# A change to a kernel

A Trainium2 kernel in raw Bass. Each change is traced through the code before it is run; then its result is given, and at the end why.

## The inputs

The reference program's inputs, by name, type and shape:

~~~text
x: float32 [4, 1024, 256]
ctx_1024: float32 [4, 77, 256]
L0_ffn_gate_w: float32 [16, 256]
L0_ffn_gate_b: float32 [16]
L0_ffn_We1: float32 [16, 256, 128]
L0_ffn_be1: float32 [16, 128]
L0_ffn_We2: float32 [16, 128, 256]
L0_ffn_be2: float32 [16, 256]
L0_ffn_We3: float32 [16, 256, 128]
L0_ffn_be3: float32 [16, 128]
L0_ffn_ws1: float32 [256, 256]
L0_ffn_bs1: float32 [256]
L0_ffn_ws2: float32 [256, 256]
L0_ffn_bs2: float32 [256]
L0_ffn_ws3: float32 [256, 256]
L0_ffn_bs3: float32 [256]
~~~

## The kernel

This version passes the check below. Parts that the changes do not touch are left out, as marked.

~~~python
import concourse.bass as bass
from concourse import mybir
ALU = mybir.AluOpType
ACT = mybir.ActivationFunctionType
AX = mybir.AxisListType
F32 = mybir.dt.float32
BF16 = mybir.dt.bfloat16
I32 = mybir.dt.int32
P = 128
QUAD = 32
B, S, D = 4, 1024, 256
CTX = 77
KC = D // P
CH = S // QUAD
LANES = 16
CW = S // LANES
# ... lines 17 to 25 stand in the diff
TILES = B * S // P
TOK = B * S
E = 16
G = 4
I = 128
MS = 2
SLOT_TILES = (2 * TOK + E * (P - 1)) // P
SPARE_TILES = 16
RG = TOK + P
ROW = D + 2
# ... lines 36 to 41 stand in the diff
EPS = 1e-5
ROUND = 1.5 * 2.0 ** 23
GT = 8
LAG = 2
# ... lines 46 to 48 left out
def build(nc, x, ctx, gate_w, gate_b, we1, be1, we2, be2, we3, be3, ws1, bs1, ws2, bs2, ws3, bs3, out):
# ... lines 50 to 53 left out
    def sem(name):
        return nc.alloc_semaphore(name)
    cost_skew = nc.dram_tensor("cost_skew", (2 * P * RUN + 4 * LANES * CH,), F32, kind="Internal").ap()
    mask_skew = nc.dram_tensor("mask_skew", (P, 2, NT + LANES, CH), BF16, kind="Internal").ap()
    slot_rows = nc.dram_tensor("slot_rows", (E * RG + SPARE_TILES * P, ROW), F32, kind="Internal").ap()
    results = nc.dram_tensor("results", (DUMP, D), F32, kind="Internal").ap()
    top = [(nc.sbuf_base + 63) // 64 * 64]
    def size(shape, dt):
        n = 2 if dt is BF16 else 4
        for k in shape[1:]:
            n *= k
        return (n + 31) // 32 * 32
    def place(name, shape, dt=F32, at=None):
        cursor = top if at is None else at
        off = cursor[0]
        cursor[0] = off + size(shape, dt)
        assert cursor[0] <= nc.sbuf_usable_end, (name, cursor[0])
        return nc.alloc_sbuf_tensor_at(name, shape, dt, offset=off)
# ... lines 72 to 85 left out
    xk = place("xk", [P, TILES, XW])
    w13_at = top[0]
    w13 = place("w13", [P, KC, E, WD])
    w2_at = top[0]
    w2 = place("w2", [P, E, WD])
    cost = place("cost", [P, CTX, CH], at=[w2_at])
# ... lines 92 to 96 left out
    gwT = place("gwT", [P, KC, E])
    gb = place("gb", [P, E])
    fill = place("fill", [P, ROW])
    before = place("before", [P, P], BF16)
# ... lines 101 to 108 left out
    landed = place("landed", [P, 8], I32)
    fill_row = place("fill_row", [P, E], I32)
    idx = place("idx", [P, 8], I32)
    low_e = place("low_e", [P, G, G])
# ... lines 113 to 125 stand in the diff
    F = place("F", [P, NT, W])
    v_at = top[0]
    V = place("V", [P, NT + 1, W], BF16)
    A = place("A", [P, NT + 1, W], BF16)
# ... lines 130 to 147 stand in the diff
    bs2b = place("bs2b", [P, D], at=cursor)
    minus = place("minus", [P, P], BF16, at=cursor)
    bs2_part = place("bs2_part", [P, 2, D], BF16, at=cursor)
    meet = place("meet", [P, 2 * CW + 1], at=cursor)
    met = place("met", [P, 2 * CW + 1], at=cursor)
    carry = place("carry", [P, 1], at=cursor)
    cand = place("cand", [P, W], at=cursor)
    hit = place("hit", [P, W], at=cursor)
# ... lines 156 to 161 left out
    past = place("past", [P, W + 1], at=cursor)
    step1 = place("step1", [P, W], at=cursor)
    seed = place("seed", [P, W], at=cursor)
    seeds = place("seeds", [P, W], at=cursor)
    side = place("side", [P, 1], at=cursor)
    side_in = place("side_in", [P, 1], at=cursor)
    assert cursor[0] <= r_at
    zeros = place("zeros", [P, 2 * LANES * CH], at=[m_at])
    ctx_sq = place("ctx_sq", [P, KC, B, CTX], at=[m_at + 4096])
    gw = place("gw", [E, D], at=[m_at + 8192])
    mask = place("mask", [P, 2, NT, CH], BF16, at=[r_at])
# ... lines 173 to 207 left out
    assert cursor[0] <= front_end, (cursor[0], front_end)
# ... lines 209 to 214 left out
    assert cursor[0] <= prev_at
    cursor = [cursor[0]]
    back = [place(f"back{g}", [P, 4, 2, D], at=cursor) for g in range(2)]
    assert cursor[0] <= prev_at
    back += [place("back2", [P, 4, 2, D], at=[low]), place("back3", [P, 4, 2, D], at=[r_at])]
    assert low + size([P, 4, 2, D], F32) <= r_at
# ... lines 221 to 223 left out
    psD = [ps(f"psD{h}", [P, 4, P]) for h in range(2)]
    psC = [ps(f"psC{i}", [P, 512]) for i in range(2)]
    psA = [psC[c][:, 0:B * CTX] for c in range(KC)]
    psM = psD[1][:, :, :].rearrange("p a b -> p (a b)")[:, 0:B * CTX]
# ... lines 228 to 234 stand in the diff
    psB = psC[1][:, 0:D]
    psX = [psD[h][:, 0:2, :].rearrange("p a b -> p (a b)") for h in range(2)]
    psH = [psT[0][h][:, 0:2, :].rearrange("p a b -> p (a b)") for h in range(2)] + [psC[h][:, 0:2 * P] for h in range(2)]
    psY = [psT[1][h][:, 0:2, :].rearrange("p a b -> p (a b)") for h in range(2)]
    psZ = [[psT[1][j][:, :, :].rearrange("p a b -> p (a b)") for j in range(2)], [psC[j][:, :] for j in range(2)]]
# ... lines 240 to 242 left out
    def gather_bank(T):
        return ((psC[0], psC[1], spare)[T % 3] if T < GT else psC[T % 2])[:, 0:XW]
    def turned_bank(g, j):
        bank = psT[g % 2][j][0:KR, :, :].rearrange("p a b -> p (a b)").bitcast(BF16)
# ... lines 247 to 256 left out
    def load_expert(eng, regs, i, c):
        eng.reg_load(regs[c % 8], etab[0:1, bass.ds(8 * i + c, 1)])
# ... lines 259 to 263 left out
    def pipeline(eng, step):
        for c in range(-2, 15):
            step(0, c)
        with eng.Fori(1, LOOPS + 1) as i:
            for c in range(7, 15):
                step(i, c)
        for c in range(8 * LOOPS + 15, SLOT_TILES + 3):
# ... lines 271 to 279 stand in the diff
    const_ready = sem("const_ready")
    pool_step = sem("pool_step")
    dve_step = sem("dve_step")
    var_ready = sem("var_ready")
# ... lines 284 to 291 left out
    ctx_turned = sem("ctx_turned")
    ctxT_ready = sem("ctxT_ready")
# ... lines 294 to 313 left out
    parts_ready = sem("parts_ready")
# ... lines 315 to 339 left out
    mean_step = sem("mean_step")
    x_mean_step = sem("x_mean_step")
# ... lines 342 to 352 left out
    ctx_gate_read = sem("ctx_gate_read")
# ... lines 354 to 380 left out
    split_step = sem("split_step")
# ... lines 382 to 392 left out
        at = PAD + b * (QUAD * RUN - PAD) + CH * lo
        dst = bass.AP(tensor=cost_skew.tensor, offset=at, ap=[[RUN, QUAD], [HALF + 2 * PAD * b, 2], [1, (hi - lo) * CH]])
        return dst
    def raw_in(h, lo, hi):
        n = (hi - lo) * CH
        dst = raw[h:P:2, :, lo:hi, :].rearrange("p s t k -> p s (t k)")
        if h == 0:
            src = bass.AP(tensor=cost_skew.tensor, offset=PAD + lo * CH, ap=[[2 * RUN - CH, P // 2], [RUN, 2], [1, n]])
        else:
            src = bass.AP(tensor=cost_skew.tensor, offset=PAD + HALF + RUN + (lo - LANES + 1) * CH,
                          ap=[[2 * RUN + CH, P // 2], [-RUN, 2], [1, n]])
        return dst, src
    def mask_rows(b, h, lo, hi):
        dst = maskU[QUAD * b:QUAD * b + QUAD, BACK * h + lo:BACK * h + hi, :].rearrange("p i k -> p (i k)")
        n = (hi - lo) * CH
        if h == 0:
            src = bass.AP(tensor=mask_skew.tensor, offset=QUAD * b * 2 * SEG + lo * CH,
                          ap=[[4 * SEG + CH, LANES], [SEG, 2], [1, n]])
        else:
            src = bass.AP(tensor=mask_skew.tensor, offset=(QUAD * b + 1) * 2 * SEG + SEG + (lo + LANES - 1) * CH,
                          ap=[[4 * SEG - CH, LANES], [-SEG, 2], [1, n]])
        return dst, src
    def bands(t, part):
        lo, hi = PARTS[part]
        if hi == NT:
            return bass.AP(tensor=t, offset=lo * CH, ap=[[CTX * CH, P], [0, 1], [1, (CTX - 2 * lo) * CH]])
        return bass.AP(tensor=t, offset=lo * CH, ap=[[CTX * CH, P], [(CTX - hi - lo) * CH, 2], [1, (hi - lo) * CH]])
    with nc.Block() as block:
        @block.sync
        def _(sp):
# ... lines 423 to 432 stand in the diff
                dst = bass.AP(tensor=cost_skew.tensor, offset=b * (QUAD * RUN - PAD),
                              ap=[[RUN, QUAD], [HALF + 2 * PAD * b, 2], [1, PAD]])
                sp.dma_start(dst, zeros[QUAD * b:QUAD * b + QUAD, :].rearrange("p (h n) -> p h n", h=2)
                             ).then_inc(pads_zeroed, 16)
            sp.dma_start(mask_skew[:, :, NT:NT + LANES, :].rearrange("p s t k -> p s (t k)"),
                         zeros[:, 0:PAD].bitcast(BF16).rearrange("p (s n) -> p s n", s=2)).then_inc(pads_zeroed, 16)
            sp.wait_ge(pads_zeroed, 16 * (B + 1))
            for part, (lo, hi) in enumerate(PARTS):
                sp.wait_ge(cost_ready[part], 1)
                for b in range(B):
                    sp.dma_start(ends_out(b, lo, hi),
                                 ends[QUAD * b:QUAD * b + QUAD, :, lo:hi, :].rearrange("p h t k -> p h (t k)")
                                 ).then_inc(cost_out, 16)
                sp.wait_ge(cost_out, 16 * B * (part + 1))
                for h in range(2):
                    sp.dma_start(*raw_in(h, lo, hi)).then_inc(cost_in[part], 16)
# ... lines 449 to 466 left out
            for n in range(SPARE_TILES):
                sp.dma_start(slot_rows[E * RG + n * P:E * RG + (n + 1) * P, :], fill[:, :]).then_inc(spare_filled, 16)
            for part, lo in enumerate(MASK_CUTS):
                hi = NT if part == 0 else MASK_CUTS[part - 1]
                sp.wait_ge(mask_ready, part + 1)
                sp.dma_start(mask_skew[:, :, lo:hi, :].rearrange("p s t k -> p s (t k)"),
                             mask[:, :, lo:hi, :].rearrange("p s t k -> p s (t k)")).then_inc(mask_out, 16)
# ... lines 474 to 481 left out
            for e in range(E):
                sp.reg_load(sp_row[e % 4], fill_row[0:1, e:e + 1])
                at = sp.snap(sp_row[e % 4], min_val=e * RG, max_val=e * RG + TOK)
                sp.dma_start(slot_rows[bass.ds(at, P), :], fill[:, :]).then_inc(filled, 16)
            sp.wait_ge(h_ready, 2 * 4)
            sp.dma_start(b2[:, :, 0:D], be2.partition_broadcast(P)).then_inc(biases_loaded, 16)
            def load_slots(i, u):
                sp.reg_load(sp_row[u % 4], rowtab[0:1, bass.ds(8 * i + u, 1)])
                at = sp.snap(sp_row[u % 4], min_val=0, max_val=E * RG + (SPARE_TILES - 1) * P)
                sp.dma_start(xs[:, u, :], slot_rows[bass.ds(at, P), :]).then_inc(xs_loaded[u], 16)
# ... lines 492 to 520 left out
            for g in range(7):
                sp.wait_ge(combined, g + 1)
                sp.dma_start(out_rows[:, 4 * g:4 * g + 4, :], xk[:, 4 * g:4 * g + 4, 0:D]).then_inc(out_done, 16)
            for j in range(2):
                sp.wait_ge(z_used, 2 * 7 + j + 1)
                sp.dma_start(out_rows[:, 28 + 2 * j:30 + 2 * j, :], xk[:, 28 + 2 * j:30 + 2 * j, 0:D]).then_inc(out_done, 16)
# ... lines 527 to 530 left out
        def _(pool):
# ... lines 532 to 538 left out
            pool.affine_select(out=ident[:, :], in_=ident[:, :], compare_op=ALU.not_equal, fill=1.0, base=0,
                               pattern=[[-1, P]], channel_multiplier=1).then_inc(const_ready, 1)
# ... lines 541 to 545 left out
            pool.affine_select(out=before[:, :], in_=before[:, :], compare_op=ALU.is_gt, fill=0.0, base=0,
                               pattern=[[1, P]], channel_multiplier=-1).then_inc(const_ready, 1)
            pool.affine_select(out=low_e[:, :, :], in_=low_e[:, :, :], compare_op=ALU.is_gt, fill=0.0, base=0,
                               pattern=[[1, G], [-1, G]], channel_multiplier=0).then_inc(const_ready, 1)
            pool.iota(rev_e[:, :], [[-1, E]], base=E, channel_multiplier=0,
                      allow_small_or_imprecise_dtypes=True).then_inc(const_ready, 1)
            pool.iota(lanes[:, :], [[-1, 8]], base=7, channel_multiplier=0,
                      allow_small_or_imprecise_dtypes=True).then_inc(const_ready, 1)
            pool.iota(first_row[:, :], [[RG, E]], base=0, channel_multiplier=0,
                      allow_small_or_imprecise_dtypes=True).then_inc(const_ready, 1)
            for n, (lo, each) in enumerate(((0, TOK // (P // 2)), (P // 2, P // (P // 2)))):
                pool.wait_ge(const_ready, 7 + n)
                pool.iota(base_e[lo:lo + P // 2, :], [[each, E]], base=0, channel_multiplier=0,
                          allow_small_or_imprecise_dtypes=True).then_inc(const_ready, 1)
            pool.wait_ge(const_ready, 9)
            pool.iota(ids[:, :], [[2, TILES]], base=0, channel_multiplier=2 * TILES,
                      allow_small_or_imprecise_dtypes=True).then_inc(const_ready, 1)
            pool.iota(ramp[:, :], [[1, QUAD]], base=0, channel_multiplier=0,
                      allow_small_or_imprecise_dtypes=True).then_inc(ramp_ready, 1)
# ... lines 565 to 597 stand in the diff
            pool.wait_ge(cst_ready, len(PARTS))
            pool.memset(maskU[:, NT:BACK, :], 0.0).then_inc(mask_padded, 1)
            pool.wait_ge(mask_turned, 4)
            pool.iota(tile_no[:, :], [[1, SLOT_TILES]], base=0, channel_multiplier=0,
                      allow_small_or_imprecise_dtypes=True).then_inc(tables_ready, 1)
            pool.wait_ge(tables_ready, 1)
            pool.iota(tile_row[:, :], [[P, SLOT_TILES]], base=0, channel_multiplier=1,
# ... lines 605 to 644 left out
        def _(act):
            act.dma_start(gw[:, :], gate_w).then_inc(weights_loaded, 16)
            act.preload_act_table_set("natural_log_exp_and_others")
            act.wait_ge(ctx_turned, 1)
            for c in range(KC):
                act.activation(ctxT[:, c, :, :].rearrange("p b i -> p (b i)"), psA[c], ACT.Copy,
                               scale=2.0).then_inc(ctxT_ready, 1)
# ... lines 652 to 654 left out
            def copy_turned(n):
# ... lines 656 to 658 left out
                for c in range(KC):
                    ins = act.activation(xT[:, n % 2, c, :, :], psT[n % 2][c][:, :, :], ACT.Copy)
                ins.then_inc(xT_act, 1)
            def inverse_std(h):
# ... lines 663 to 666 left out
                act.activation(sm[:, 1, s], sm[:, 3, s], ACT.Exp, scale=-0.5).then_inc(std_ready, 1)
            def scaled(n):
                act.wait_ge(dist_ready, n + 1)
                act.wait_ge(norm_ready, n // 4 + 1)
                for k in range(4 * n, 4 * n + 4):
                    ins = act.activation(cost[:, :, k], psD[n % 2][:, k % 4, 0:CTX], ACT.Identity,
                                         scale=sm[:, 1, k:k + 1], bias=sm[:, 9, k:k + 1])
                ins.then_inc(dist_act, 1)
            copy_turned(0)
            act.wait_ge(gate_turned, 1)
            act.activation(gwT[:, :, :], psW, ACT.Copy).then_inc(gate_ready, 1)
            copy_turned(1)
            act.wait_ge(aa_spread, 1)
            act.activation(aa_row[:, :], psS, ACT.Copy).then_inc(row_ready, 1)
# ... lines 681 to 688 left out
            for part in range(len(PARTS)):
# ... lines 690 to 696 left out
                act.activation(r, r, ACT.Exp, scale=-0.5).then_inc(inverted, 1)
            def skewed(part):
                lo, hi = PARTS[part]
                act.wait_ge(cost_in[part], 32)
                act.activation(cst[:, lo:hi, 1:W].rearrange("p t (s k) -> p t s k", s=2),
                               raw[:, :, lo:hi, :].rearrange("p s t k -> p t s k"), ACT.Copy).then_inc(cst_ready, 1)
            def turned_rows(n):
                act.wait_ge(nat_turned, n + 1)
                if n >= 2:
                    act.wait_ge(x_gated, n - 1)
# ... lines 707 to 734 stand in the diff
            act.activation(bs2_rows[0:1, :], bs2b[0:1, :], ACT.Copy)
            act.activation(bs2_part[:, 0, :], bs2b[:, :], ACT.Copy).then_inc(bs2_step, 1)
            act.wait_ge(bs2_left, 1)
            act.activation(bs2_rows[QUAD:QUAD + 1, :], psB[QUAD:QUAD + 1, :], ACT.Copy)
            act.activation(bs2_part[:, 1, :], psB, ACT.Copy).then_inc(bs2_step, 1)
            act.wait_ge(bs2_left, 2)
            act.activation(bs2_rows[2 * QUAD:2 * QUAD + 1, :], psB[2 * QUAD:2 * QUAD + 1, :],
                           ACT.Copy).then_inc(bs2_split, 1)
            act.wait_ge(mask_out, 16 * len(MASK_CUTS))
            for b in range(B):
                act.dma_start(*mask_rows(b, 1, *MASK_READS[-1])).then_inc(mask_in_act, 16)
            def mask_turns(g):
                act.wait_ge(mask_turned, g + 1)
                act.activation(maskT[:, GT * g + 4:GT * g + 8, :].rearrange("i t p -> i (t p)"),
                               turned_bank(g, 1), ACT.Copy).then_inc(maskT_act, 1)
            mask_turns(0)
            act.wait_ge(const_ready, CONSTS)
            act.activation(stage[:, :, D:D + 1], ids[:, :].unsqueeze(2), ACT.Copy).then_inc(ids_staged, 1)
            def turned2(n):
                act.wait_ge(x2_turned, n + 1)
                lo = n % 2 * 2 * P
                act.activation(x2T[:, n // 2, :, lo:lo + 2 * P],
                               psD[0][:, :, :].rearrange("p (c u) t -> p c (u t)", c=KC),
                               ACT.Copy).then_inc(x2T_ready, 1)
# ... lines 759 to 770 left out
            def squares(*Ts):
                for T in Ts:
# ... lines 773 to 777 left out
                    act.activation(square[:, T % 2, :], xk[:, T, 0:D], ACT.Square, bias=xk[:, T, XM:XW],
                                   accum_out=sm[:, 2, T:T + 1]).then_inc(squared2, 1)
# ... lines 780 to 783 left out
            for g in range(TILES // GT):
# ... lines 785 to 787 left out
                act.activation(sm[:, 3, s], sm[:, 2, s], ACT.Ln, scale=1.0 / D, bias=eps[:, :]).then_inc(log2_ready, 1)
                act.wait_ge(log2_ready, g + 1)
                act.activation(sm[:, 1, s], sm[:, 3, s], ACT.Exp, scale=-0.5).then_inc(std2_ready, 1)
# ... lines 791 to 814 left out
            def act_step_of(i, c):
                q = 8 * i + c
                if live(i, c + 2):
# ... lines 818 to 821 left out
                    act.activation(w_now[:, (c + 2) % 4, 1, :], w13f[:, bass.ds(E * WD + e, 2 * I)],
                                   ACT.Copy).then_inc(w_act, 1)
                    act.wait_ge(x_turned, q + 3)
                    act.activation(xsT[:, (c + 2) % 4, :, :].rearrange("p c t -> p (c t)"),
                                   psX[c % 2], ACT.Copy).then_inc(xT_copied, 1)
                if live(i, c):
# ... lines 828 to 831 left out
                    act.activation(sg[:, c % 2, :], psH[c % 4][:, 0:P], ACT.Silu,
                                   bias=w13f[:, bass.ds(e + D, 1)]).then_inc(silu_done, 1)
# ... lines 834 to 836 left out
            def scale_rows(g, *ws):
                act.wait_ge(tail_in[g], 16)
                for w in ws:
                    for T in range(4 * g, 4 * g + 4):
                        ins = act.activation(back[g][:, T % 4, w, :], back[g][:, T % 4, w, :], ACT.Copy,
                                             scale=wt[:, w, T:T + 1])
                    ins.then_inc(scaled_rows, 1)
# ... lines 844 to 857 left out
        def _(pe):
            pe.wait_ge(const_ready, 2)
            pe.wait_ge(ctx_loaded, 16)
            for c in range(KC):
                for b in range(B):
                    mm = pe.transpose(psC[c][:, b * CTX:(b + 1) * CTX], ctx_sb[:, b, c * P:(c + 1) * P],
                                      ident[0:CTX, 0:CTX])
            mm.then_inc(ctx_turned, 1)
            pe.wait_ge(weights_loaded, 16)
            for c in range(KC):
                mm = pe.transpose(psW[:, c, :], gw[:, c * P:(c + 1) * P], ident[0:E, 0:E])
            mm.then_inc(gate_turned, 1)
            def centre():
                pe.wait_ge(ctxT_ready, KC)
                for c in range(KC):
                    mm = pe.matmul(psM, mean_w[:, :], ctxT[:, c, :, :].rearrange("p b i -> p (b i)"),
                                   start=(c == 0), stop=(c == KC - 1))
                mm.then_inc(mean_spread, 1)
                pe.wait_ge(squares_ready, KC)
                for b in range(B):
                    for c in range(KC):
                        mm = pe.matmul(psS[QUAD * b:QUAD * b + QUAD, :], ones[:, :], ctx_sq[:, c, b, :],
                                       start=(c == 0), stop=(c == KC - 1))
                mm.then_inc(aa_spread, 1)
# ... lines 882 to 885 left out
            def turn(n):
# ... lines 887 to 890 left out
                for c in range(KC):
                    for k in range(4):
                        mm = pe.transpose(psT[h][c][:, k, :], xk[:, 4 * n + k, c * P:(c + 1) * P], ident[:, :])
                mm.then_inc(turned, 1)
            def distances(n):
                h = n % 2
                pe.wait_ge(xT_act, n + 1)
                if n == 0:
                    pe.wait_ge(ctxT_ready, 2 * KC)
# ... lines 900 to 902 left out
                for k in range(4):
                    for b in range(B):
                        for c in range(KC):
                            mm = pe.matmul(psD[h][QUAD * b:QUAD * b + QUAD, k, 0:CTX],
                                           xT[:, h, c, k, QUAD * b:QUAD * b + QUAD], ctxT[:, c, b, :],
                                           start=(c == 0), stop=(c == KC - 1))
                mm.then_inc(dist_ready, 1)
# ... lines 910 to 914 left out
                    distances(n - 1)
            distances(7)
            pe.wait_ge(gate_ready, 1)
            for c in range(KC):
# ... lines 919 to 931 stand in the diff
                    pe.wait_ge(nat_copied, n - 1)
                for c in range(KC):
                    for k in range(4):
                        mm = pe.transpose(psT[n % 2][c][:, k, :], xk[:, 4 * n + k, c * P:(c + 1) * P], ident[:, :])
                mm.then_inc(nat_turned, 1)
            def gate(n):
                pe.wait_ge(nat_copied, n + 1)
                for k in range(4):
                    for c in range(KC):
                        mm = pe.matmul(psL[:, 4 * n + k, :], xT[:, n % 2, c, k, :], gwT[:, c, :],
                                       start=(c == 0), stop=(c == KC - 1))
                mm.then_inc(x_gated, 1)
            pe.wait_ge(xT_act, 8)
            pe.wait_ge(dist_act, 4)
            pe.wait_ge(dist_dve, 4)
            for n in range(8):
# ... lines 948 to 953 stand in the diff
            pe.wait_ge(minus_ready, 1)
            pe.wait_ge(bs2_step, 1)
            pe.matmul(psB, ident[:, :], bs2b[:, :], start=True, stop=False)
            pe.matmul(psB, minus[:, :], bs2_part[:, 0, :], start=False, stop=True).then_inc(bs2_left, 1)
# ... lines 958 to 963 left out
            pe.wait_ge(mask_ready, len(MASK_CUTS))
            warm_up(16)
            pe.wait_ge(mask_padded, 1)
            pe.wait_ge(mask_in, 16 * (2 * B * (len(MASK_READS) - 1) + B))
            pe.wait_ge(mask_in_act, 16 * B)
            def turn_mask(T):
                dst = turned_bank(T // GT, T % GT // 4)[:, T % 4 * P:(T % 4 + 1) * P]
                pe.transpose(dst[0:BACK, :], maskU[:, 0:BACK, T], identb[:, :])
                mm = pe.transpose(dst[BACK:KR, :], maskU[:, BACK:KR, CH - 1 - T], identb[:, :])
                if T % GT == GT - 1:
                    mm.then_inc(mask_turned, 1)
            for T in range(2 * GT):
                turn_mask(T)
            def gather(T):
# ... lines 978 to 987 left out
                for part in range(3):
                    for b in range(B):
                        mm = pe.matmul(bank[QUAD * b:QUAD * b + QUAD, :], maskT[:, T, QUAD * b:QUAD * b + QUAD],
                                       ctx_parts[:, part, b, :], start=(part == 0), stop=(part == 2))
                mm.then_inc(gathered, 1)
            def turn2(n):
# ... lines 994 to 996 left out
                for u in range(2):
                    for c in range(KC):
                        mm = pe.transpose(psD[0][:, 2 * c + u, :], stage[:, 2 * n + u, c * P:(c + 1) * P], ident[:, :])
                mm.then_inc(x2_turned, 1)
            def ranks(g):
# ... lines 1002 to 1008 left out
                for t in range(GT - 1):
                    later = GT - 1 - t
                    mm = pe.matmul(psR[:, GT * g + t + 1:GT * g + GT, :], onesb[:, :],
                                   ohb[:, GT * g + t, :].unsqueeze(1).to_broadcast([P, later, E]),
                                   start=False, stop=(t == GT - 2))
                mm.then_inc(ranked, 1)
            def shared_h_part(g, m, w):
                if w == 0:
                    if g == 0:
                        pe.wait_ge(maskT_ready, B)
                        pe.wait_ge(maskT_act, B)
# ... lines 1020 to 1024 left out
                for c in range(KC):
                    mm = pe.matmul(psT[m][w][:, :, :].rearrange("p a b -> p (a b)"),
                                   (sw1, sw3)[w][:, c, m * P:(m + 1) * P], x2T[:, g, c, :],
                                   start=(c == 0), stop=(c == KC - 1))
                if w:
                    mm.then_inc(h_ready, 1)
# ... lines 1031 to 1033 left out
            def shared_z_tile(g, j, u):
# ... lines 1035 to 1044 left out
                for m in range(MS):
                    mm = pe.matmul(z, silu[:, silu_half(g), m, (2 * j + u) * P:(2 * j + u + 1) * P], sw2[:, m, :],
                                   start=False, stop=(m == MS - 1))
                if u:
                    mm.then_inc(z_ready, 1)
            def shared_z(g):
# ... lines 1051 to 1057 stand in the diff
            for T in range(GT + 5):
                gather(T)
                if T % GT < 4:
                    first = 2 * GT + T // GT * GT + 2 * (T % GT)
# ... lines 1062 to 1071 left out
            pe.wait_ge(maskT_ready, B)
            pe.wait_ge(maskT_act, B)
# ... lines 1074 to 1105 left out
            def pe_step_of(i, c):
                q = 8 * i + c
                if live(i, c + 2):
# ... lines 1109 to 1112 left out
                    for k in range(KC):
                        mm = pe.transpose(psX[r % 2][:, k * P:(k + 1) * P], xs[:, r % 8, k * P:(k + 1) * P], ident[:, :])
                    mm.then_inc(x_turned, 1)
                if live(i, c):
# ... lines 1117 to 1121 left out
                    for lo in (0, I):
                        for k in range(KC):
                            mm = pe.matmul(psH[c % 4][:, lo:lo + P], w_now[:, c % 4, k, lo:lo + I],
                                           xsT[:, c % 4, k, :], start=(k == 0), stop=(k == KC - 1))
                    mm.then_inc(h_done, 1)
# ... lines 1127 to 1148 left out
        def _(dve):
            done = [0]
            def link(ins):
                done[0] += 1
                ins.then_inc(dve_step, 1)
                dve.wait_ge(dve_step, done[0])
            def start(ins):
                done[0] += 1
                ins.then_inc(dve_step, 1)
# ... lines 1158 to 1169 left out
            def statistics(g):
                dve.wait_ge(x_loaded[g], 16)
                for k in range(8 * g, 8 * g + 8):
                    ins = dve.bn_stats(stats[:, k, :], xk[:, k, 0:D])
# ... lines 1174 to 1187 left out
            def squared(n):
                dve.wait_ge(dist_ready, n + 1)
                dve.wait_ge(norm_ready, n // 4 + 1)
                for k in range(4 * n, 4 * n + 4):
                    ins = dve.tensor_scalar(cost[:, :, k], psD[n % 2][:, k % 4, 0:CTX], sm[:, 1, k:k + 1],
                                            sm[:, 9, k:k + 1], ALU.mult, ALU.add)
                ins.then_inc(dist_dve, 1)
            dve.wait_ge(const_ready, 2)
            dve.tensor_copy(identb[:, :], ident[:, :]).then_inc(parts_ready, 1)
            def pick(one, gap):
# ... lines 1198 to 1209 left out
            for c in range(KC):
                dve.tensor_tensor(ctxT[:, c, :, :].rearrange("p b i -> p (b i)"), psM,
                                  ctxT[:, c, :, :].rearrange("p b i -> p (b i)"), ALU.subtract).then_inc(ctxT_ready, 1)
# ... lines 1213 to 1228 left out
            def clip(part):
                lo, hi = PARTS[part]
# ... lines 1231 to 1235 left out
                ins = dve.tensor_tensor(c, c, row, ALU.add)
                if part == 0:
                    link(ins)
                    ins = dve.tensor_scalar(bands(cost, part), bands(cost, part), 0.0, None, ALU.max)
                ins.then_inc(clipped, 1)
            def refine(part):
                lo, hi = PARTS[part]
                c, r, d, i = (bands(m, part) for m in (cost, root, rest, inv))
                if part == 0:
                    dve.wait_ge(clipped, 1)
                    dve.wait_ge(pads_zeroed, 16 * (B + 1))
# ... lines 1247 to 1251 left out
                for h, (at, one) in enumerate(((lo * CH, 1), ((CTX - lo) * CH - 1, -1))):
                    ins = dve.scalar_tensor_tensor(out=ends[:, h, lo:hi, :].rearrange("p t k -> p (t k)"),
                                                   in0=flat(rest, at, one), scalar=1.5, in1=flat(root, at, one),
                                                   op0=ALU.add, op1=ALU.mult)
                ins.then_inc(cost_ready[part], 1)
# ... lines 1257 to 1263 left out
            dve.tensor_tensor(gwT[:, :, :], gwT[:, :, :], psG.unsqueeze(1).to_broadcast([P, KC, E]),
                              ALU.subtract).then_inc(gate_centred, 1)
# ... lines 1266 to 1272 left out
            def left_wins(t):
                dve.tensor_tensor(M[:, t, 1:W], R[:, t + 1, 0:CW], M[:, t, 1:W], ALU.is_lt)
            onward = [max(q - 2, 0) if q % 2 == 0 else min(q + 2, QUAD - 1) for q in range(QUAD)]
            homeward = [min(q + 2, QUAD - 2) if q % 2 == 0 else max(q - 2, 1) for q in range(QUAD)]
            across = [q ^ 1 for q in range(QUAD)]
            for t in range(NT):
# ... lines 1279 to 1284 stand in the diff
                start(dve.tensor_tensor_scan(R[:, t + 1, :], M[:, t, :], cst[:, t, :], BIG,
                                             ALU.min, ALU.add))
                if t:
                    left_wins(t - 1)
                settle()
                if t + 1 < NT:
                    dve.stream_shuffle(M[:, t + 1, 0:1], R[:, t + 1, CW:W], onward)
                if t == 0:
                    link(dve.memset(R[:, 1, 0:1], BIG))
            def rev(tns, at, n):
# ... lines 1295 to 1297 left out
                return bass.AP(tensor=tns, offset=at, ap=[[row, P], [-1, n]])
            last = R[:, NT, :]
            dve.tensor_copy(meet[:, 0:1], last[:, CW:W])
            start(dve.tensor_tensor(meet[:, 1:W], last[:, 0:CW], last[:, 1:W], ALU.min))
            start(dve.tensor_tensor(meet[:, W:], last[:, 0:CW], last[:, 1:W], ALU.is_le))
            dve.stream_shuffle(carry[:, :], last[:, CW:W], onward)
            left_wins(NT - 1)
            settle()
            link(dve.stream_shuffle(met[:, :], meet[:, :], across))
            start(dve.tensor_tensor(cand[:, 1:W], last[:, 1:W], rev(met, CW, CW), ALU.add))
# ... lines 1308 to 1348 left out
            for t in range(NT - 1, -1, -1):
# ... lines 1350 to 1358 left out
                ins = path(t)
                if t:
                    settle()
                if t in MASK_CUTS:
                    ins.then_inc(mask_ready, 1)
# ... lines 1364 to 1368 left out
            def take(*Ts):
                for T in Ts:
# ... lines 1371 to 1373 left out
                    dve.tensor_tensor(xk[:, T, :], gather_bank(T), xk[:, T, :], ALU.add).then_inc(x2_ready, 1)
# ... lines 1375 to 1394 left out
            def select(g):
                s = slice(GT * g, GT * g + GT)
                po = orig[:, s, :]
                HE = GT * E
# ... lines 1399 to 1404 left out
                hi, lo = (line(a)[:, 0:HE // 2] for a in (t1, t2))
# ... lines 1406 to 1437 left out
            def count(g):
# ... lines 1439 to 1443 left out
                else:
                    ins = dve.tensor_tensor(prevb[:, g + 1, :], t2[:, 0, :], prevb[:, g, :], ALU.add)
                    if g == TILES // GT - 1:
                        ins.then_inc(totals_ready, 1)
# ... lines 1448 to 1466 left out
            dve.wait_ge(x_mean_step, TILES)
# ... lines 1468 to 1470 left out
            for g in range(TILES // GT):
# ... lines 1472 to 1480 left out
                dve.tensor_tensor(sm[:, 4, s], xk[:, s, XM], sm[:, 1, s], ALU.mult).then_inc(norm2_ready, 1)
                settle()
                link(dve.tensor_reduce(r1[:, :], t1[:, :, :], AX.X, ALU.max))
                dve.tensor_tensor(t1[:, :, :], t1[:, :, :], over_e(r1[:, :]), ALU.subtract).then_inc(shifted, 1)
# ... lines 1485 to 1536 left out
            def dve_step_of(i, c):
# ... lines 1538 to 1546 left out
                if live(i, c + 2):
# ... lines 1548 to 1551 left out
                    dve.tensor_copy(w_now[:, (c + 2) % 4, 0, :], w13f[:, bass.ds(e, 2 * I)]).then_inc(w_dve, 1)
                if live(i, c):
# ... lines 1554 to 1557 left out
                    dve.scalar_tensor_tensor(out=idx[:, c % 8:c % 8 + 1], in0=xs[:, c % 8, D + 1:ROW],
                                             scalar=rowf[:, bass.ds(q, 1)], in1=xs[:, c % 8, D:D + 1],
                                             op0=ALU.not_equal, op1=ALU.add).then_inc(id_copied, 1)
# ... lines 1561 to 1569 left out
            whole = (1, 2, 3, 4, 7)
            parts_of = (0, 2, 4, 6, 8, 9, 10, 12)
            def combine(g, w):
                rows = xk[:, 4 * g:4 * g + 4, 0:D]
                if g in whole or (g and w):
                    dve.wait_ge(scaled_rows, parts_of[g] - 1 + w)
                    ins = dve.tensor_tensor(rows, back[g][:, :, w, :], rows, ALU.add)
                else:
                    dve.wait_ge(tail_in[g], 16)
                    for T in range(4 * g, 4 * g + 4):
                        ins = dve.scalar_tensor_tensor(out=xk[:, T, 0:D], in0=back[g][:, T % 4, w, :],
                                                       scalar=wt[:, w, T:T + 1], in1=xk[:, T, 0:D],
                                                       op0=ALU.mult, op1=ALU.add)
                if w and g < 7:
                    ins.then_inc(combined, 1)
# ... lines 1585 to 1635 left out
~~~

## The check

Each version is built for the chip and then run in the instruction-level simulator with its race detector on. The run must end, and the outputs must be finite and agree with the reference within bounds. A version can fail by a data race, a semaphore race, a deadlock, NaN or inf, wrong values, a read of memory that it has not written, or a refusal by the build. The simulator fills memory that was never written with NaN and refuses most reads of bytes that still belong to an earlier tile.

## Change 1, to the kernel above

~~~diff
--- before.py
+++ after.py
@@ -17,9 +17,10 @@
 W = CW + 1
 NT = (CTX + LANES - 1) // 2
 PARTS = ((0, 8), (8, 20), (20, NT))
-MASK_CUTS = (30, 14, 5, 0)
-MASK_READS = ((14, NT), (5, 14), (0, 5))
+MASK_CUTS = (28, 13, 0)
+MASK_READS = ((13, NT), (0, 13))
 BACK = 64
+PICK = 7
 KR = BACK + NT
 RUN = CH * (CTX + 1)
 SEG = CH * (NT + LANES)
@@ -36,6 +37,7 @@
 WD = D + 2
 XW = D + E + 1
 XM = D + E
+PW = 3 * B * XW // PICK
 DUMP = 2 * TOK
 BIG = 1e30
 TINY = 1.2e-38
@@ -113,13 +115,16 @@
     rev_e = place("rev_e", [P, E])
     bs2_rows = place("bs2_rows", [P, D], BF16)
     eps = place("eps", [P, 1])
-    ctx_mean = place("ctx_mean", [KR, B])
+    ctx_mean = place("ctx_mean", [CTX, B])
     low = top[0]
     ends = place("ends", [P, 2, NT, CH])
     r_at = top[0]
     R = place("R", [P, NT + 1, W])
     top[0] = r_at + 13504
     m_at = top[0]
+    split_at = m_at - size([CTX, 3, B, XW], BF16)
+    ctx_split = place("ctx_split", [CTX, 3, B, XW], BF16, at=[split_at])
+    split_row = (split_at - r_at) // (4 * W)
     M = place("M", [P, NT, W])
     cst = place("cst", [P, NT, W])
     f_at = top[0]
@@ -130,18 +135,17 @@
     raw_at = top[0]
     raw = place("raw", [P, 2, NT, CH])
     xT = place("xT", [P, 2, KC, 4, P])
-    ctx_sb_at = top[0]
     ctx_sb = place("ctx_sb", [CTX, B, D])
-    ctx_rest = place("ctx_rest", [KR, B, D], at=[ctx_sb_at])
-    ctx2 = place("ctx2", [KR, B, D])
+    ctx_rest = place("ctx_rest", [CTX, B, D])
     ctxT = place("ctxT", [P, KC, B, CTX])
     top[0] = max(top[0], m_at + 82336)
     front_end = top[0]
     aa_row = place("aa_row", [P, CTX])
     ctx_parts = place("ctx_parts", [KR, 3, B, XW], BF16)
     root = place("root", [P, CTX, CH], at=[v_at])
-    ctxR = place("ctxR", [P, KC, B, NT], at=[v_at + size([P, CTX, CH], F32)])
-    assert v_at + size([P, CTX, CH], F32) + size([P, KC, B, NT], F32) <= raw_at
+    pick_at = v_at + size([P, CTX, CH], F32)
+    pick = place("pick", [CTX, KR], BF16, at=[pick_at])
+    assert pick_at + size([CTX, KR], BF16) <= raw_at
     inv = place("inv", [P, CTX, CH], at=[f_at])
     rest = place("rest", [P, CTX, CH], at=[m_at])
     cursor = [low]
@@ -228,7 +232,7 @@
     psS = psC[0][:, 384:384 + CTX]
     psG = psC[0][:, 464:464 + E]
     psW = psD[0][:, 0, 0:KC * E].rearrange("p (c e) -> p c e", c=KC)
-    psQ = psC[1][0:KR, 0:B * E].rearrange("i (b e) -> i b e", b=B)
+    psQ = psC[1][0:CTX, 0:B * E].rearrange("i (b e) -> i b e", b=B)
     psL = psD[0][:, :, :].rearrange("p a b -> p (a b)").rearrange("p (t e) -> p t e", e=E)
     psR = psD[1][:, :, :].rearrange("p a b -> p (a b)").rearrange("p (t e) -> p t e", e=E)
     psN = psC[0][:, 0:E]
@@ -271,9 +275,10 @@
             step(0, c)
     x_loaded = [sem(f"x_loaded{g}") for g in range(4)]
     ctx_loaded = sem("ctx_loaded")
-    ctx2_loaded = sem("ctx2_loaded")
     ramp_ready = sem("ramp_ready")
-    ctx_reversed = sem("ctx_reversed")
+    ctx_picked = sem("ctx_picked")
+    picks_copied = sem("picks_copied")
+    pick_ready = sem("pick_ready")
     cst_ready = sem("cst_ready")
     mask_padded = sem("mask_padded")
     pads_zeroed = sem("pads_zeroed")
@@ -423,10 +428,6 @@
             sp.dma_start(ctx_sb[:, :, :], ctx.rearrange("b i d -> i b d")).then_inc(ctx_loaded, 16)
             for g in range(4):
                 sp.dma_start(xk[:, 8 * g:8 * g + 8, 0:D], x_rows[:, 8 * g:8 * g + 8, :]).then_inc(x_loaded[g], 16)
-            sp.dma_start(ctx2[0:BACK, :, :], ctx[:, 0:BACK, :].rearrange("b i d -> i b d")).then_inc(ctx2_loaded, 16)
-            for i in range(NT):
-                sp.dma_start(ctx2[BACK + i:BACK + i + 1, :, :],
-                             ctx[:, CTX - 1 - i:CTX - i, :].rearrange("b i d -> i b d")).then_inc(ctx2_loaded, 16)
             sp.wait_ge(zeros_ready, 1)
             sp.wait_ge(x_loaded[3], 16)
             for b in range(B):
@@ -565,33 +566,34 @@
             pool.memset(fill[:, 0:D], 0.0).then_inc(fill_ready, 1)
             pool.iota(fill[:, D:ROW], [[1, 2]], base=DUMP, channel_multiplier=1,
                       allow_small_or_imprecise_dtypes=True).then_inc(fill_ready, 1)
-            pool.wait_ge(ctxT_ready, 2 * KC)
-            flipped = bass.AP(tensor=ctxT, offset=CTX - 1, ap=[[KC * B * CTX, P], [CTX, KC * B], [-1, NT]])
-            pool.tensor_copy(ctxR[:, :, :, :].rearrange("p c b i -> p (c b) i"), flipped).then_inc(ctx_reversed, 1)
-            pool.wait_ge(ctx2_loaded, 16 * (NT + 1))
-            pool.wait_ge(ctx_turned, 1)
-            pool.tensor_copy(ctx_rest[:, :, :], ctx2[:, :, :])
-            pool.tensor_copy(ctx_parts[:, 0, :, 0:D], ctx2[:, :, :]).then_inc(split_step, 1)
+            pool.memset(pick[:, :], 0.0).then_inc(pick_ready, 1)
+            pool.wait_ge(ctx_loaded, 16)
+            pool.tensor_copy(ctx_rest[:, :, :], ctx_sb[:, :, :])
+            pool.tensor_copy(ctx_split[:, 0, :, 0:D], ctx_sb[:, :, :]).then_inc(split_step, 1)
             pool.wait_ge(split_step, 1)
-            pool.tensor_tensor(ctx_rest[:, :, :], ctx_rest[:, :, :], ctx_parts[:, 0, :, 0:D],
+            pool.tensor_tensor(ctx_rest[:, :, :], ctx_rest[:, :, :], ctx_split[:, 0, :, 0:D],
                                ALU.subtract).then_inc(split_step, 1)
             pool.wait_ge(split_step, 2)
-            pool.tensor_copy(ctx_parts[:, 1, :, 0:D], ctx_rest[:, :, :]).then_inc(split_step, 1)
+            pool.tensor_copy(ctx_split[:, 1, :, 0:D], ctx_rest[:, :, :]).then_inc(split_step, 1)
             pool.wait_ge(split_step, 3)
-            pool.tensor_tensor(ctx_rest[:, :, :], ctx_rest[:, :, :], ctx_parts[:, 1, :, 0:D],
+            pool.tensor_tensor(ctx_rest[:, :, :], ctx_rest[:, :, :], ctx_split[:, 1, :, 0:D],
                                ALU.subtract).then_inc(split_step, 1)
             pool.wait_ge(split_step, 4)
-            pool.tensor_copy(ctx_parts[:, 2, :, 0:D], ctx_rest[:, :, :]).then_inc(split_step, 1)
+            pool.tensor_copy(ctx_split[:, 2, :, 0:D], ctx_rest[:, :, :]).then_inc(split_step, 1)
+            pool.wait_ge(pick_ready, 1)
+            for lo, hi, base, step in ((0, BACK, 0, -1), (BACK, KR, 1 - CTX, 1)):
+                pool.affine_select(out=pick[:, lo:hi], in_=pick[:, lo:hi], compare_op=ALU.not_equal, fill=1.0, base=base,
+                                   pattern=[[step, hi - lo]], channel_multiplier=1).then_inc(pick_ready, 1)
             pool.wait_ge(split_step, 5)
             pool.wait_ge(ctx_gate_read, 1)
-            left, whole = ctx_rest[:, :, 0:E + 1], ctx2[:, :, 0:E + 1]
+            left, whole = ctx_rest[:, :, 0:E + 1], ctx_sb[:, :, 0:E + 1]
             pool.tensor_copy(left, whole)
-            pool.tensor_copy(ctx_parts[:, 0, :, D:XW], whole).then_inc(split_step, 1)
+            pool.tensor_copy(ctx_split[:, 0, :, D:XW], whole).then_inc(split_step, 1)
             for part in range(2):
                 pool.wait_ge(split_step, 6 + 2 * part)
-                pool.tensor_tensor(left, left, ctx_parts[:, part, :, D:XW], ALU.subtract).then_inc(split_step, 1)
+                pool.tensor_tensor(left, left, ctx_split[:, part, :, D:XW], ALU.subtract).then_inc(split_step, 1)
                 pool.wait_ge(split_step, 7 + 2 * part)
-                ins = pool.tensor_copy(ctx_parts[:, part + 1, :, D:XW], left)
+                ins = pool.tensor_copy(ctx_split[:, part + 1, :, D:XW], left)
                 if part == 0:
                     ins.then_inc(split_step, 1)
             ins.then_inc(parts_ready, 2)
@@ -707,28 +709,37 @@
                 for c in range(KC):
                     ins = act.activation(xT[:, n % 2, c, :, :], psT[n % 2][c][:, :, :], ACT.Copy)
                 ins.then_inc(nat_copied, 1)
+            def mean_rows(lo, hi):
+                for T in range(lo, hi):
+                    if T >= 2:
+                        act.wait_ge(x_mean_step, T - 1)
+                    act.activation(psC[0][:, T % 2 * D:T % 2 * D + D], xk[:, T, 0:D], ACT.Copy, scale=-1.0 / D,
+                                   accum_out=xk[:, T, XM:XW]).then_inc(x_mean_step, 1)
             skewed(0)
             act.wait_ge(ctx_gated, 1)
             act.wait_ge(split_step, 5)
             for b in range(B):
-                act.activation(ctx_rest[:, b, :], ctx2[:, b, :], ACT.Copy, scale=-1.0 / D,
+                act.activation(ctx_rest[:, b, :], ctx_sb[:, b, :], ACT.Copy, scale=-1.0 / D,
                                accum_out=ctx_mean[:, b:b + 1]).then_inc(mean_step, 1)
+            act.wait_ge(mean_step, B)
+            act.activation(ctx_sb[:, :, E:E + 1], ctx_mean[:, :].unsqueeze(2), ACT.Copy)
+            act.activation(ctx_sb[:, :, 0:E], psQ, ACT.Copy, scale=-0.5).then_inc(ctx_gate_read, 1)
+            turned_rows(0)
             skewed(1)
-            act.wait_ge(mean_step, B)
-            act.activation(ctx2[:, :, E:E + 1], ctx_mean[:, :].unsqueeze(2), ACT.Copy)
-            act.activation(ctx2[:, :, 0:E], psQ, ACT.Copy, scale=-0.5).then_inc(ctx_gate_read, 1)
-            turned_rows(0)
             turned_rows(1)
+            turned_rows(2)
             skewed(2)
-            for n in range(2, 8):
+            for n in range(PICK):
+                act.wait_ge(ctx_picked, n + 1)
+                act.activation(ctx_parts[:, :, :, :].rearrange("r s b d -> r (s b d)")[:, PW * n:PW * n + PW],
+                               psC[n % 2][0:KR, 0:PW], ACT.Copy).then_inc(picks_copied, 1)
+            act.wait_ge(picks_copied, PICK)
+            for n in range(3, 8):
                 turned_rows(n)
+                mean_rows(6 * (n - 3), 6 * (n - 2))
             act.wait_ge(x_gated, 8)
             act.activation(xk[:, :, D:XM], psL, ACT.Copy).then_inc(x_gate_ready, 1)
-            for T in range(TILES):
-                if T >= 2:
-                    act.wait_ge(x_mean_step, T - 1)
-                act.activation(psC[0][:, T % 2 * D:T % 2 * D + D], xk[:, T, 0:D], ACT.Copy, scale=-1.0 / D,
-                               accum_out=xk[:, T, XM:XW]).then_inc(x_mean_step, 1)
+            mean_rows(30, TILES)
             act.wait_ge(bs2_loaded, 16)
             act.wait_ge(bs2_zeroed, 1)
             act.activation(minus[:, :], ident[:, :], ACT.Copy, scale=-1.0).then_inc(minus_ready, 1)
@@ -919,13 +930,9 @@
                 mm = pe.matmul(psG, mean_w[:, :], gwT[:, c, :], start=(c == 0), stop=(c == KC - 1))
             mm.then_inc(gate_mean, 1)
             pe.wait_ge(gate_centred, 1)
-            pe.wait_ge(ctx_reversed, 1)
             for b in range(B):
                 for c in range(KC):
-                    pe.matmul(psQ[0:BACK, b, :], ctxT[:, c, b, 0:BACK], gwT[:, c, :], start=(c == 0), stop=(c == KC - 1))
-                for c in range(KC):
-                    mm = pe.matmul(psQ[BACK:KR, b, :], ctxR[:, c, b, :], gwT[:, c, :],
-                                   start=(c == 0), stop=(c == KC - 1))
+                    mm = pe.matmul(psQ[:, b, :], ctxT[:, c, b, :], gwT[:, c, :], start=(c == 0), stop=(c == KC - 1))
             mm.then_inc(ctx_gated, 1)
             def turn_nat(n):
                 if n >= 2:
@@ -948,6 +955,15 @@
                 turn_nat(n)
                 if n:
                     gate(n - 1)
+                if n == 2:
+                    pe.wait_ge(parts_ready, 3)
+                    pe.wait_ge(pick_ready, 3)
+                    for k in range(PICK):
+                        if k >= 2:
+                            pe.wait_ge(picks_copied, k - 1)
+                        pe.matmul(psC[k % 2][0:KR, 0:PW], pick[:, :],
+                                  ctx_split[:, :, :, :].rearrange("i s b d -> i (s b d)")[:, PW * k:PW * k + PW],
+                                  start=True, stop=True).then_inc(ctx_picked, 1)
             gate(7)
             pe.wait_ge(ctx_gate_read, 1)
             pe.wait_ge(bs2_loaded, 16)
@@ -1051,7 +1067,7 @@
                 for j in range(2):
                     for u in range(2):
                         shared_z_tile(g, j, u)
-            pe.wait_ge(parts_ready, 3)
+            pe.wait_ge(picks_copied, PICK)
             pe.wait_ge(shared_small, 96)
             pe.wait_ge(bs2_split, 1)
             pe.wait_ge(x_mean_step, TILES)
@@ -1279,6 +1295,8 @@
                 for part, (lo, _) in enumerate(PARTS):
                     if t == lo:
                         dve.wait_ge(cst_ready, part + 1)
+                if t + 2 == split_row:
+                    dve.wait_ge(ctx_picked, PICK)
                 start(dve.tensor_tensor(M[:, t, 1:W], R[:, t, 0:CW], R[:, t, 1:W], ALU.min))
                 dve.tensor_tensor(F[:, t, 1:W], R[:, t, 0:CW], R[:, t, 1:W], ALU.is_le)
                 settle()
~~~

### Trace

1. The diff, in order.
   - Constants: `MASK_CUTS` 4→3 entries, `MASK_READS` 3→2, `PICK = 7`, `PW`.
   - Layout: `ctx_mean` 77 rows; `ctx_split` under `m_at`, inside the `R` span; `ctx_rest` separate, `ctx2` and `ctxR` gone; `pick` in the V/A span.
   - `psQ` becomes 77 rows. Semaphores `ctx_picked`, `picks_copied`, `pick_ready` replace two.
   - SP: `ctx2` loads gone.
   - Pool: split goes to `ctx_split`; `pick` built.
   - ACT: reordered, copies picks into `ctx_parts`, `mean_rows` interleaved.
   - PE: one gate group per b; seven pick matmuls; later wait is `picks_copied`.
   - DVE: one wait in the forward loop.

2. Sizes. XW = 273, so 3·4·273 = 3276 and PW = 468 exactly; 468 fp32 = 1872 bytes fit a 2 KiB bank. NT = 46, KR = 110. Seven slices cover 0..3275, so every byte of `ctx_parts` gets written.

3. Layout in bytes. `ctx_split` takes 6552→6560, so it begins at r_at + 6944 and ends at `m_at`. `split_row` = 6944 // 260 = 26. `pick` is 220→224 bytes at v_at + 9856, ending at 10080; V plus A span 12224 up to `raw_at`. The front end sums to 11968·3 + 12224 + 11776 + 8192 + 4096 + 4096 + 2464 = 78752, below 82336, so nothing after it moves.

4. Does the scan overwrite `ctx_split` while PE reads it? The scan at t writes `R[:, t + 1, :]`. Row 25 ends at 6760, below 6944; row 26 spans 6760..7019 and overlaps. Row 26 is written at t = 25. `if t + 2 == split_row: dve.wait_ge(ctx_picked, PICK)` fires at t = 24, one trip early, and all seven matmuls have then completed. At t = 0 only row 1 is touched. `mask` at `r_at` is written after this loop on the same engine. The Pool's own accesses precede `parts_ready`, which PE awaited. Ordered.

5. Does that wait close a cycle? DVE at t = 24 needs `ctx_picked` 7, whose last matmul (k = 6) needs `picks_copied` 5. ACT reaches its copies after `skewed(2)`, needing `cost_in[2]`, fed by SP after `cost_ready[2]`; DVE itself needs `cst_ready` 3 at t = 20, so that part is already complete by t = 24. PE's picks need `parts_ready` 3 = DVE's identb copy plus Pool's 2. Pool needs `ctx_gate_read`, which ACT gives before `skewed(1)`. No cycle.

6. ACT against PE in the transposes. PE runs turn 0, turn 1, gate 0, turn 2, gate 1, then picks. `turned_rows(2)` wants `nat_turned` 3 and `x_gated` 1, both before the picks. gate(1) wants `nat_copied` 2. Picks: k = 2 waits for 1 copy, k = 6 for 5; ACT copy n waits `ctx_picked` n + 1. Afterwards `turn_nat(3)` wants `nat_copied` 2, gate(2) wants 3, both there; `turned_rows(3)` wants `nat_turned` 4 and `x_gated` 2. For n = 7, `turn_nat(7)` wants `nat_copied` 6, given by `turned_rows(5)`. It runs through.

7. PSUM banks for the picks. psC[1] held `psQ`, read by ACT before `ctx_gate_read`, which lies upstream of `parts_ready`. psC[0] held `psS`, copied by ACT earlier in its queue, and `psG`, read by DVE before `gate_centred`, which PE awaited. During the picks PE writes bank k % 2 only after copy k − 2 is done, while ACT reads the other. The Trainium skill's PSUM page makes a same-bank overlap of two engines an error; none occurs. Each matmul has start, so each overwrites.

8. `mean_rows` now writes psC[0] amid the gates. Could PE be in that bank? Gates write `psL` in psD[0] and transposes write psT; the picks are complete because ACT awaited them. psB lies in psC[1] and follows `minus_ready`. Ranges: n = 3..7 gives 0–6, 6–12, …, 24–30, then 30–32: 32 rows, with the T − 1 wait kept inside. The accumulator writes column 272 of `xk`, while PE reads 0..255 and the gate copy writes 256..271.

9. Pool split counts. The first two copies give 1, then 2, 3, 4, 5. After the gate, 6; part 0 gives 7 and 8; part 1 gives 9, and the last copy adds 2 to `parts_ready`. Each dependent Pool read has its wait, including across the Q7 cores. Columns 0..255 and 256..272 are all filled for the three parts, so no NaN enters the matmul.

10. `ctx_sb` reuse. Pool reads it after `ctx_loaded`. ACT writes columns 0..16 only after `ctx_turned`, `split_step` 5 and `mean_step` 4, so PE, Pool and ACT have read the original. ACT's junk output to `ctx_rest` also follows `split_step` 5, and Pool rewrites `ctx_rest` after `ctx_gate_read`. Is dropping Pool's `ctx_turned` wait harmful? `ctx_rest` no longer aliases `ctx_sb`, so Pool only reads there. The removed `ctxT_ready` wait served the flipped copy, which is gone.

11. `pick` values. Memset of all 77×110, then waited at 1. First select: p − j = 0 gives one at p = j for 0..63. Second: 1 − 77 + p + j = 0 gives p = 76 − j, for j = 0 → 76, j = 45 → 31, the same order as the removed row loads. The two selects have disjoint columns, and PE waits for 3. A one-hot bf16 matmul returns each bf16 part exactly, and the ACT copy to bf16 loses nothing. A's later writers are in lines left out; the printed forward loop writes none of it.

12. `psQ`: for each b two chained matmuls, start then stop, closed before the next group in the bank, rows 0..76 all written. `ctxT` is ready since `distances(0)`.

13. Mask cuts. The backward loop increments at t = 28, 13, 0: three, matching `len(MASK_CUTS)`. The (13, NT) read starts at step 13 or later for both halves (lane shifts add 0..15, up to zeroed pads), and steps from 13 are out after the second cut; (0, 13) follows the third. ACT's last read awaits 48. PE's `mask_in` becomes 16·(8 + 4) = 192. SP's issue of these reads is left out, as it was; the two tuples keep their one-entry difference.

14. Weighing. The riskiest new access is PE's read of `ctx_split` against DVE's write of R row 26; the wait at t = 24 closes it. The banks, counts and selection matrix also hold. What remains open is only unseen aliases in the R and V/A spans. The forecast is that the version passes.

Verdict before the run: it passes the check (chance of passing: 85 in 100).

### Result

The version passed the check. It also gave the right result on a Trainium2 chip.

## Why change 1 passed

A near version failed with a data race:

~~~text
RaceCondition: Single-core race (core 0)
WRITE(psC0) without proper synchronization with prior op READ(psC0) which is Activation instruction #73, but this WRITE is only synchronized with Activation instructions through #71.
Prior Instruction I-1367 : ACT Activation wait:S[ctx_picked]>=7 out=[dt.bfloat16@ctx_parts_106_set+2808:[[3276, 110], [1, 468]]] in=[dt.float32@psC0_set:[[512, 110], [1, 468]], 0, 1, 0] func=ActivationFunctionType.Copy  update:S[picks_copied]++1
[cut]
~~~

From that version to this one:

~~~diff
--- before.py
+++ after.py
@@ -734,4 +734,5 @@
                 act.activation(ctx_parts[:, :, :, :].rearrange("r s b d -> r (s b d)")[:, PW * n:PW * n + PW],
                                psC[n % 2][0:KR, 0:PW], ACT.Copy).then_inc(picks_copied, 1)
+            act.wait_ge(picks_copied, PICK)
             for n in range(3, 8):
                 turned_rows(n)
~~~

The easiest place to break is bank `psC[0]` on ScalarE itself. The last pick copy, n = 6, reads `psC[n % 2][0:KR, 0:PW]`, which is `psC[0]`. After `turned_rows(3)`, the moved `mean_rows(0, 6)` writes `psC[0][:, 0:D]` at T = 0 with no wait of its own, because the `x_mean_step` wait starts at T = 2.

What keeps it right is `act.wait_ge(picks_copied, PICK)`: all 7 copies have completed before that write.

The near version differs by that line alone. Its message names the read: I-1367, waiting on `ctx_picked` >= 7, output offset 2808 = 6 · 468, so n = 6, Activation #73. Synchronization reached only #71, which fits n = 4: PE's last pick matmul waits for `picks_copied` 5, and ACT inherits that through `ctx_picked` 7. The waits in `turned_rows(3)` ask for nothing later than that. The writer is not named; it is likely the T = 0 activation.

The deciding rule comes from the message: program order on one engine does not order a compute write after an earlier compute read of the same bytes; a completion wait or an explicit drain must. The skill pages call ScalarE's queue strict FIFO and show a same-engine read-after-write going stale, but do not measure this write-after-read. The near version on a chip: not run.

The trace in hindsight. The forecast was right. Step 4 closed the overlap of R row 26 with `ctx_split`, and its numbers recount: offset 6944, row 26 at 6760..7019, written at t = 25, wait at t = 24. Step 8 tested `psC[0]` only against PE's accesses. It never set ACT's own n = 6 read against the T = 0 write, and no step named the added `picks_copied` wait as what orders them, so the near version's fault went unseen. Step 4's place for `mask` and step 11's view of A's later writers rested partly on left-out lines. The clean run settles the doubt about unseen aliases in the R and V/A spans for the simulator's check.

To carry over. When a block that writes a PSUM bank is moved up behind reads of that bank on the same engine, check for a wait that covers the last read's completion, or an explicit drain; a wait on the producer's semaphore covers only the reads that the producer's own waits cover.
